# A change to a kernel

A Trainium2 kernel in raw Bass. Each change is traced through the code before it is run; then its result is given, and at the end why.

## The inputs

From the reference program:

~~~python
kernel_name = 'mk_gnn_preln_d2_gnn_r16_56b960'
~~~

The reference program's inputs, by name, type and shape:

~~~text
x: float32 [6250, 256]
src: int32 [100000]
dst: int32 [100000]
edge_weight1: float32 [100000, 1]
node_vec1: float32 [6250, 1]
L0_gnn_Wq: float32 [256, 256]
L0_gnn_bq: float32 [256]
L0_gnn_Wk: float32 [256, 256]
L0_gnn_bk: float32 [256]
L0_gnn_Wv: float32 [256, 256]
L0_gnn_bv: float32 [256]
L1_gnn_att_w1: float32 [513, 256]
L1_gnn_att_b1: float32 [256]
L1_gnn_att_w2: float32 [256, 1]
L1_gnn_att_b2: float32 [1]
L1_gnn_mlp_w1: float32 [256, 256]
L1_gnn_mlp_b1: float32 [256]
L1_gnn_mlp_w2: float32 [256, 256]
L1_gnn_mlp_b2: float32 [256]
~~~

## The kernel

This version passes the check below. Parts that the changes do not touch are left out, as marked.

~~~python
import itertools
import math
from contextlib import ExitStack
import concourse.bass as bass
from concourse import mybir
F32 = mybir.dt.float32
BF16 = mybir.dt.bfloat16
I32 = mybir.dt.int32
I16 = mybir.dt.int16
ALU = mybir.AluOpType
ACT = mybir.ActivationFunctionType
AX = mybir.AxisListType
P = 128
NODES, DIM, HEADS = 6250, 256, 8
DH = DIM // HEADS
EDGES = 100000
SPAN = 2
ROWS = P - 1
STRIPES = (slice(0, P - 16), slice(P - 16, ROWS))
NB = -(-NODES // ROWS)
NP_ = NB * ROWS
ET = -(-EDGES // (SPAN * P)) * SPAN
PAD_NODE = NP_ - 1
STEPS = -(-(ET + NB - 1) // 16) * 16
SCOL = -(-STEPS // P)
SP_ = SCOL * P
HD = DH + 1
AW = HEADS * HD
TW = DIM + 1
# ... lines 30 to 34 left out
G = 8
class Links:
    def __init__(self, eng, sem, base=0):
        self.eng, self.sem, self.base, self.n = eng, sem, base, 0
    def mark(self, ins):
        ins.then_inc(self.sem, 1)
        self.n += 1
    def wait(self, back=0):
        self.eng.wait_ge(self.sem, self.base + (self.n - back))
class Mem:
    pass
class Stage(ExitStack):
# ... lines 47 to 53 left out
    def gather_sem(self, m, name):
        return m.ctx.enter_context(self.nc.semaphore(f"{self.tag}_{name}"))
# ... lines 56 to 67 left out
def bcast(ap, n):
    return ap.unsqueeze(2).to_broadcast([ap.shape[0], ap.shape[1], n])
# ... lines 70 to 102 left out
LOW, HIGH = 7, 17
# ... lines 104 to 110 left out
    b, last = t >> (level - LOW), (ET - 1) >> (level - LOW)
    return 1.0 if b % 2 == 1 or b == last else -1.0
def fill_signs(nc, m, pool, put):
    ln = Links(pool, put)
# ... lines 115 to 119 left out
    for level in LEVELS:
        row, size = m.sign[:, level - LOW - 1, :], 1 << (level - LOW)
# ... lines 122 to 128 left out
        odd = [t for t in range(ET) if want[t] != have[t]]
# ... lines 130 to 141 left out
class Products:
    HALF = RB // 2
    STATS = ((0, 4), (4, 8), (8, 12), (12, 16), (16, 20), (20, 20), (20, 23), (23, 26), (26, 28), (28, 30))
    UNITS = 7
    def __init__(self, nc, m, ctx):
        sb = lambda n, s, d=F32: ctx.enter_context(nc.sbuf_tensor(f"qkv_{n}", s, d))
        pb = lambda n, s: ctx.enter_context(nc.psum_tensor(f"qkv_{n}", s, F32))
        sem = ctx.sem
        self.nc, self.m, self.done, self.unit_at = nc, m, 0, 0
        slots, at = m.first_slots, [m.sign_words]
# ... lines 152 to 154 left out
        self.vec, self.rest = take(8)[0:96, :], take(8)[0:96, :]
        self.parts = take(12)[0:96, :].bitcast(BF16).rearrange("p (n c) -> p n c", c=8)
        self.ones3 = take(P // 2).bitcast(BF16)
        self.eps, m.odd, m.lane_i = take(1), take(1), take(1).bitcast(I32)
        assert at[0] <= FIRST_SLOT
        at[0] = FIRST_SLOT
        self.rows = take(2 * self.HALF * 2 * DIM).rearrange("p (n b d) -> p n b d", n=2, b=self.HALF)
# ... lines 162 to 182 left out
        for rows in STRIPES:
# ... lines 184 to 192 left out
        for rows in STRIPES:
# ... lines 194 to 210 left out
        V, parts = self.nc.vector, self.parts
        ln = Links(dve, self.split)
# ... lines 213 to 229 left out
        V = self.nc.vector
# ... lines 231 to 242 left out
    def product(self, bank, n, w):
        TE = self.nc.tensor
# ... lines 245 to 267 left out
    def stats(self, act, g, first, last):
        A, stat = self.nc.scalar, self.stat
        for s in range(first, last):
            kind, b = divmod(s, RB)
            row = self.x[:, g % 2, b, :]
# ... lines 273 to 304 left out
    def scalar(self, act, count):
        A = self.nc.scalar
        for u in range(self.unit_at, self.unit_at + count):
            n, part = divmod(u, self.UNITS)
# ... lines 309 to 311 left out
            elif part <= 4:
                g, j = n // RB + 1, n % RB
                first, last = self.STATS[j]
# ... lines 315 to 327 left out
class Order:
    def __init__(self, nc, m, ctx, tag, key_in, other_in, weighed, e):
        sb = lambda n, s, d: ctx.enter_context(nc.sbuf_tensor(f"{tag}_{n}", s, d))
        sem = lambda n: ctx.sem(f"{tag}_{n}")
        self.key_in, self.other_in, self.weighed, self.e = key_in, other_in, weighed, e
        self.W = 2 if weighed else 1
        SC = steps_cols(SPAN)
# ... lines 335 to 339 left out
        tail = m.low_tail.shape[1]
# ... lines 341 to 359 left out
def sort_both(nc, m, by_dst, by_src):
    with Stage(nc, "sorts") as ctx:
        sb = lambda n, s, d: ctx.enter_context(nc.sbuf_tensor(f"sort_{n}", s, d))
        pb = lambda n, s: ctx.enter_context(nc.psum_tensor(f"sort_{n}", s, F32))
        sem = ctx.sem
        guest = Products(nc, m, ctx)
        D = Order(nc, m, ctx, "by_dst", m.in_dst, m.in_src, False, by_dst)
        S = Order(nc, m, ctx, "by_src", m.in_src, m.in_dst, True, by_src)
        SC, N = steps_cols(SPAN), steps_cols(SPAN) * P * SPAN * P
# ... lines 369 to 380 left out
        part = sb("part", [P, 2, SC, SPAN, P], F32)
# ... lines 382 to 385 left out
        put, signed, made, w_zeroed = sem("put"), sem("signed"), sem("made"), sem("w_zeroed")
# ... lines 387 to 391 left out
        rows = lambda ap: ap.rearrange("p (j e) -> p j e", e=P)
# ... lines 393 to 395 left out
        with nc.Block() as block:
            @block.sync
            def _(sp):
# ... lines 399 to 443 left out
                for n, first in enumerate((P - 1, P + SPAN * P)):
                    ends = D.e.marks[0:1, first:first + N].rearrange("o (j s x) -> s (o j) x", s=P, x=SPAN * P)
# ... lines 446 to 468 left out
            def _(dve):
# ... lines 470 to 480 left out
                first = Links(dve, made)
# ... lines 482 to 506 left out
                def network(o, between):
# ... lines 508 to 549 left out
                    def in_rows(size, mirrored, from_psum=None):
                        half = size // 2
# ... lines 552 to 611 left out
                def finish(o, step):
                    ln, sm, stp, blk_i = ln_of[o], sm_of[o], o.stp, o.blk_i
                    tile, block, lift, off = (stp[:, j, 0:SC] for j in range(4))
# ... lines 615 to 725 left out
            def _(pe):
# ... lines 727 to 758 left out
                def turn_parts(o, to, rows_of):
                    for i in range(SPAN):
                        spot = place(to, SPAN, i, SC)
# ... lines 762 to 789 left out
            def _(act):
                A = nc.scalar
                lm = Links(act, S.w_moved)
                def copy(w, n, s):
                    act.wait_ge(S.wv, 2 * s)
                    A.copy(w[(s + 1) % 2][:, 0:n], w[s % 2][:, 0:n]).then_inc(S.w_copied, 1)
# ... lines 796 to 885 left out
        self.eng, self.ns, self.ln = eng, ns, ln
# ... lines 887 to 898 left out
def mid_stage(nc, m):
    with Stage(nc, "mid") as ctx:
        sb = lambda n, s, d=F32: ctx.enter_context(nc.sbuf_tensor(f"mid_{n}", s, d))
        pb = lambda n, s: ctx.enter_context(nc.psum_tensor(f"mid_{n}", s, F32))
        sem = ctx.sem
        HALF = RB // 2
        wts, bias = sb("wts", [P, 2, 2, DIM]), sb("bias", [P, DIM])
# ... lines 906 to 909 left out
        ln_st = sb("ln", [P, 2, 5, RB])
# ... lines 911 to 925 left out
        exists = lambda g: 0 <= g < ROUNDS
        NEGM, VAR, ROOT, RSTD, SHIFT = range(5)
        L_ = lambda g, j: ln_st[:, g % 2, j, :]
        STEPS_, HELD = ROUNDS + 3, 6
        with nc.Block() as block:
# ... lines 931 to 1100 left out
            def _(act):
# ... lines 1102 to 1104 left out
                def norm(g, first):
# ... lines 1106 to 1112 left out
                    for b in (first, first + 1):
                        A.activation(hm[:, g % 2, b, 0:DIM], x_of(g)[:, b, :], ACT.Relu, scale=L_(g, RSTD)[:, b:b + 1],
                                     bias=L_(g, SHIFT)[:, b:b + 1]).then_inc(normed, 1)
# ... lines 1116 to 1212 left out
def fin_stage(nc, m):
    with Stage(nc, "fin") as ctx:
        sb = lambda n, s, d=F32: ctx.enter_context(nc.sbuf_tensor(f"fin_{n}", s, d))
        pb = lambda n, s: ctx.enter_context(nc.psum_tensor(f"fin_{n}", s, F32))
        sem = ctx.sem
        HALF = RB // 2
        wts = sb("wts", [P, 2, 2, DIM])
        vec, rest = sb("vec", [64, 8]), sb("rest", [64, 8])
        parts = sb("parts", [64, 3, 8], BF16)
        bias = sb("bias", [P, 2 * DIM], BF16)
# ... lines 1223 to 1225 left out
        row = sb("row", [P, 8, NB])
# ... lines 1227 to 1244 left out
        LATE = 11
# ... lines 1246 to 1252 left out
        with nc.Block() as block:
            @block.sync
            def _(sp):
# ... lines 1256 to 1275 left out
                for n in range(2 * ROUNDS):
                    sp.wait_ge(sum_in, n + 1)
                    first, whole = n * HALF * ROWS, min((n + 1) * HALF * ROWS, NODES) // ROWS * ROWS
# ... lines 1279 to 1288 left out
            def _(dve):
# ... lines 1290 to 1392 left out
                def residual(n):
                    g, half = divmod(n, 2)
# ... lines 1395 to 1422 left out
            @block.scalar
            def _(act):
# ... lines 1425 to 1431 left out
                def evacuate(n, to, pt_half, turned, evac, proj):
# ... lines 1433 to 1435 left out
                    A.copy(to[:, n % 4].rearrange("p c n -> p (c n)"), pt[:, 2 * pt_half + n % 2, 0:2 * P]).then_inc(evac, 1)
# ... lines 1437 to 1455 left out
                def time_parts(n):
                    at = slice(n * HALF, (n + 1) * HALF)
                    act.wait_ge(yy_in, (n + 1) * HALF)
                    A.activation(y[:, at, 0], YY[:, at], ACT.Sqrt, bias=one).then_inc(y0_in, 1)
                def angles(g):
# ... lines 1461 to 1463 left out
                    A.activation(tmp[:, 3, :], tmp[:, 2, :], ACT.Exp, bias=m.neg_ln2[:, 0:1])
                    A.activation(tmp[:, 4, :], tmp[:, 2, :], ACT.Exp, bias=m.neg_ln2[:, 0:1], scale=-1.0).then_inc(answer, 1)
# ... lines 1466 to 1468 left out
                A.activation(S_(5), S_(2), ACT.Ln, bias=one).then_inc(answer, 1)
                asked()
                A.activation(S_(10), S_(10), ACT.Sqrt).then_inc(answer, 1)
                for p in range(SLOTS + 5):
# ... lines 1473 to 1481 left out
                    if n >= 0:
                        if chain_of(n) is not None:
# ... lines 1484 to 1494 left out
            @block.tensor
            def _(pe):
                T = nc.tensor
                pe.wait_ge(made, 4)
                pe.wait_ge(bias_in, 16)
                def turn(n, rows, pt_half, turned, evac):
                    if n >= 2:
                        pe.wait_ge(evac, n - 1)
                    for c in range(2):
                        last = T.transpose(pt[:, 2 * pt_half + n % 2, c * P:(c + 1) * P], rows[:, c * P:(c + 1) * P], m.ident[:, :])
                    last.then_inc(turned, 1)
                def project(n, bank, hT_, layer, proj):
                    T.matmul(bank, ones3[:, :], bias[:, layer * DIM:(layer + 1) * DIM], start=True, stop=False)
                    for c in range(2):
                        last = T.matmul(bank, hT_[:, n % 4, c, :], wts[:, layer, c, :], start=False, stop=(c == 1))
# ... lines 1510 to 1522 left out
                        pe.wait_ge(silu_in, n // 2 + 1)
                        turn(n, sl[:, n % 4], 1, turned2, evac2)
                    n = p - 5
                    if 0 <= n < NB:
                        pe.wait_ge(evac2, n + 1)
                        if n >= 2:
                            pe.wait_ge(o_in, n - 1)
                        project(n, p2[:, n % 2, 0:DIM], sT, 1, proj2)
class Starts:
    def __init__(self, eng, tag, off, top, most=G):
        self.eng, self.off, self.top = eng, off, top
# ... lines 1534 to 1541 stand in the diff
SUPER = ET // SPAN + NB - 1
SG = G // SPAN
WSTEPS = P // HEADS
WG = WSTEPS // G
WINDOWS = SUPER * SPAN // WSTEPS
AGROUPS = WINDOWS * WG
RING, SLOTS = 5, 6
LAG = WG + 1
BODY = RING * WG
AROUNDS = AGROUPS // BODY
assert ET % SPAN == 0 and WINDOWS * WSTEPS == SUPER * SPAN and AROUNDS * BODY == AGROUPS and WG == 2
class Turn:
    def __init__(self, i, h):
        self.i, self.h = i, h
        self.static = isinstance(i, int)
    def plus(self, d):
        q, h = divmod(self.h + d, BODY)
        return Turn(self.i + q if q else self.i, h)
    def exists(self):
        return not self.static or 0 <= self.n < AGROUPS
    @property
    def n(self):
        return self.i * BODY + self.h
    @property
    def window(self):
        return self.i * (BODY // WG) + self.h // WG
    @property
    def slot(self):
        return self.h % RING
    @property
    def wslot(self):
        return self.h // WG
    def turns(self, places):
        return self.i * (BODY // places) + self.h // places + 1
def each_turn(eng, period, extra):
    for i in range(AROUNDS):
        for h in range(BODY):
            period(Turn(i, h))
    for h in range(extra):
        period(Turn(AROUNDS, h))
def attention(nc, m, edges):
    with Stage(nc, "at") as ctx:
        sb = lambda n, s, d=F32: ctx.enter_context(nc.sbuf_tensor(f"at_{n}", s, d))
        pb = lambda n, s: ctx.enter_context(nc.psum_tensor(f"at_{n}", s, F32))
        sem = ctx.sem
        SLOT = G * 2 * DIM
        spare = [m.low[:, n * SLOT:(n + 1) * SLOT] for n in range(3)] + [m.tab_c[:, n * SLOT:(n + 1) * SLOT] for n in range(2)]
        hotT = m.tab_c[:, 2 * SLOT:2 * SLOT + 2 * G * P].rearrange("p (t n) -> p t n", t=2)
        prod = m.tab_c[:, 2 * SLOT + 2 * G * P:2 * SLOT + 2 * G * P + G * DIM].rearrange("p (k d) -> p k d", d=DIM)
        COLS = BODY
        col = m.at_col
        hot = sb("hot", [P, 2, G, P])
        pv = sb("pv", [P, 2, G, HEADS, HD])
        sc = sb("sc", [P, WSTEPS, HEADS])
        pw = sb("pw", [P, BODY // WG, WSTEPS, HEADS])
# ... lines 1597 to 1603 stand in the diff
        runs = sb("runs", [P, 2, P])
        top, shifted = (rest[:, 1 + SUPER + n * P:1 + SUPER + (n + 1) * P] for n in range(2))
        carry, came = sb("carry", [HEADS, 2 * (WSTEPS + 2)]), sb("came", [P, 2])
        drop, first, scale = sb("drop", [HEADS, 1]), sb("first", [HEADS, P]), sb("scale", [HEADS, HEADS])
        fac = sb("fac", [P, HEADS])
        junk = sb("junk", [P, 2, WSTEPS])
        spare.append(sb("slot", [P, SLOT]))
# ... lines 1611 to 1628 stand in the diff
            w = t.plus(-WG)
            return w if w.exists() else None
        def window_before(t):
            if t.h % WG != 1:
                return None
            w = t.plus(-WG - 1)
            return w if w.exists() else None
        with nc.Block() as block:
            @block.sync
            def _(sp):
                def fetch_col(t):
                    if not t.exists() or t.static and t.n < PRE_GROUPS:
                        return
                    if t.plus(-COLS).exists():
                        sp.wait_ge(hot_in, t.plus(-COLS).n + 1)
                        sp.wait_ge(weighed, 2 * t.plus(-COLS).n + 2)
                    sp.dma_start(col[:, t.h, :, :], edges.cols[:, bass.ds(t.n * G, G), :]).then_inc(col_in[t.h], 16)
                def fetch_marks(t):
                    if t.plus(-2).exists():
                        sp.wait_ge(kx_in, t.plus(-2).n * SG + SG)
                    sp.dma_start(hotT[:, t.h % 2, :], edges.lk[:, bass.ds(t.n * (G * P), G * P)].to_broadcast([P, G * P])).then_inc(bc_in[t.h % 2], 16)
                def fetch(t):
                    fetch_col(t.plus(PRE_GROUPS + 1))
                    if not t.static or t.n:
                        fetch_marks(t)
                    if t.h % WG == 0:
                        if t.plus(-BODY).exists():
                            sp.wait_ge(readied, t.plus(-BODY).window * 3 + 3)
                        sp.dma_start(pens[:, t.wslot, :],
                                     edges.pens[bass.ds(t.window * WSTEPS, WSTEPS), :].unsqueeze(1).to_broadcast([WSTEPS, HEADS, PEN])).then_inc(pen_in[t.wslot], 16)
                        sp.dma_start(breaks[:, t.wslot, :, :],
                                     edges.pens[bass.ds(t.window * WSTEPS, WSTEPS), P + 1:P + 3].unsqueeze(0).to_broadcast([HEADS, WSTEPS, 2])).then_inc(pen_in[t.wslot], 16)
                fetch_marks(Turn(0, 0))
                sp.dma_start(off[:, :], edges.off[0:1, 0:SUPER]).then_inc(c_in, 16)
                sp.dma_start(blk[:, :], edges.blk[0:1, 0:1 + SUPER].to_broadcast([P, 1 + SUPER])).then_inc(c_in, 16)
                fetch_col(Turn(0, PRE_GROUPS))
                each_turn(sp, fetch, 0)
            @block.gpsimd
            def _(pool):
                def gather_rows(t):
# ... lines 1669 to 1673 left out
                        pool.wait_ge(m.late_lines, 16 * (4 + steps_cols(SPAN)))
                    pool.wait_ge(col_in[t.h], (t.i + 1) * 16)
                    pool.sem_inc(m.nothing, 1)
                    for k in range(done, G):
                        if k % (G // 2) == 0 and t.plus(-SLOTS).exists():
                            pool.wait_ge(weighed, 2 * t.plus(-SLOTS).n + 1 + k // (G // 2))
                            pool.sem_inc(m.nothing, 1)
                        pool.indirect_dma_start(out=ring[t.n % SLOTS][:, k, :], out_offset=None, in_=m.d_qv,
                                                in_offset=bass.IndirectOffsetOnAxis(ap=col[:, t.h, k, 0:1], axis=0)).then_inc(got[t.n % SLOTS], 16)
                each_turn(pool, gather_rows, 0)
            @block.tensor
# ... lines 1685 to 1692 stand in the diff
                    if p % 2 == 0:
                        starts.fetch(t.n * SG + p, 2)
                    at = starts.values(p % 2, 1)[0]
                    if p == 0:
                        pe.wait_ge(hotT_in, t.n + 1)
                    before = t.plus(-1)
                    if before.exists():
                        pe.wait_ge(mixed, before.n * SG + p + 1)
                    for k in range(SPAN):
                        last = TE.matmul(kx[:, p, k * DIM:(k + 1) * DIM], hotT[:, t.h % 2, (SPAN * p + k) * P:(SPAN * p + k + 1) * P],
                                         m.keys[:, bass.ds(at, DIM)], start=True, stop=True)
                    last.then_inc(kx_in, 1)
                def sums(t, p):
                    if not t.exists():
                        return
                    if p == 0:
                        pe.wait_ge(hot_in, t.n + 1)
# ... lines 1710 to 1723 stand in the diff
                    if p == 0:
                        pe.wait_ge(scored, 2 * t.n)
                        if w.plus(-WG).exists():
                            pe.wait_ge(cleared, n)
                        TE.transpose(pT[:, 0:P], sc.rearrange("p k h -> p (k h)"), m.ident[:, :]).then_inc(t1_in, 1)
                    if p == 1:
                        pe.wait_ge(ended, n + 1)
                        if w.plus(-WG).exists():
                            pe.wait_ge(fac_in, n)
                        TE.matmul(ps[0:HEADS, 0:2 * WSTEPS], sel[:, :], ends.rearrange("p v k -> p (v k)"), start=True, stop=True).then_inc(m1_in, 1)
                    if p == 2:
                        pe.wait_ge(carried, 2 * n + 2)
                        both = carry[:, 0:2 * (WSTEPS + 2)].rearrange("h (v k) -> h v k", v=2)[:, :, 0:WSTEPS]
                        TE.matmul(ps[:, 4 * WSTEPS:6 * WSTEPS].rearrange("p (v k) -> p v k", v=2), selT.rearrange("h k g -> h (k g)"), both,
                                  start=True, stop=True).then_inc(m2_in, 1)
                    if p == 3:
                        pe.wait_ge(cleared, n + 1)
                        TE.transpose(ps[:, P:2 * P], shifted[:, :], m.ident[:, :]).then_inc(t2_in, 1)
                        pe.wait_ge(readied, 3 * n + 3)
                        TE.matmul(ps[:, 2 * P:2 * P + HEADS], first[:, :], scale[:, :], start=True, stop=True).then_inc(m3_in, 1)
                def period(t):
                    w, before = window_of(t), window_before(t)
                    old = t.plus(-LAG - 1)
                    for p in range(SG):
                        sums(old, p)
                        near(t if p < 2 else t.plus(1), (p + 2) % SG)
                        if w and p == 0:
                            chain(t, w, 0)
                        if w and p == 1:
                            chain(t, w, 1)
                        if w and p == 3:
                            chain(t, w, 2)
                        if before and p == 1:
                            chain(t, before, 3)
                near(Turn(0, 0), 0)
                near(Turn(0, 0), 1)
                each_turn(pe, period, LAG + 1)
            @block.scalar
# ... lines 1762 to 1783 stand in the diff
                    n = w.window
                    act.wait_ge(m3_in, n + 1)
                    act.wait_ge(t2_in, n + 1)
                    if w.plus(-BODY).exists():
# ... lines 1788 to 1794 stand in the diff
                        return
                    act.wait_ge(p_in, t.window + 1)
# ... lines 1797 to 1810 stand in the diff
                halves = m.ident[:, :].rearrange("p (k h) -> p k h", h=HEADS)
                V.tensor_reduce(pick[:, :], halves, axis=AX.X, op=ALU.add).then_inc(made, 1)
                V.tensor_reduce(sel[:, :], halves.rearrange("p k h -> p h k"), axis=AX.X, op=ALU.add).then_inc(made, 1)
                V.tensor_copy(selT[:, :, :], m.ident[0:HEADS, 0:HEADS].unsqueeze(1).to_broadcast([HEADS, WSTEPS, HEADS])).then_inc(made, 1)
# ... lines 1815 to 1825 stand in the diff
                    if half == 0:
                        dve.wait_ge(p_in, t.window + 1)
                        if t.plus(-2).exists():
                            dve.wait_ge(out_in, t.plus(-2).n * SG + SG)
                    k = slice(half * (G // 2), (half + 1) * (G // 2))
# ... lines 1831 to 1843 stand in the diff
                    if p == 0:
                        dve.wait_ge(got[t.n % SLOTS], (t.n // SLOTS + 1) * (16 * G))
                    if p % 2 == 0 and t.plus(-1).exists():
                        dve.wait_ge(scored, 2 * t.n - 1 + p // 2)
                    dve.wait_ge(kx_in, t.n * SG + p + 1)
                    V.tensor_tensor(prod[:, SPAN * p:SPAN * p + SPAN, :], ring[t.n % SLOTS][:, SPAN * p:SPAN * p + SPAN, 0:DIM],
                                    kx[:, p, :].rearrange("p (a d) -> p a d", a=SPAN), ALU.mult).then_inc(mixed, 1)
                def score(t, half):
                    if not t.exists():
                        return
                    k = slice(half * (G // 2), (half + 1) * (G // 2))
                    k0 = (t.h % WG) * G + half * (G // 2)
                    dve.wait_ge(mixed, t.n * SG + (half + 1) * (SG // 2))
                    if t.h % WG == 0 and half == 0 and t.plus(-1).exists():
# ... lines 1858 to 1871 stand in the diff
                    dve.wait_ge(pen_in[w.wslot], (w.i + 1) * 32)
                    dve.wait_ge(t1_in, n + 1)
                    V.tensor_tensor_scan(runs[:, 0, :], pen[:, 0:P], pT[:, 0:P], -BIG, ALU.add, ALU.max).then_inc(ran, 1)
                    V.tensor_tensor_scan(runs[:, 1, ::-1], pen[:, 1:P + 1][:, ::-1], pT[:, 0:P][:, ::-1], -BIG, ALU.add, ALU.max).then_inc(ran, 1)
                    dve.wait_ge(ran, 4 * n + 2)
                    V.tensor_tensor(ends[:, :, :], pick[:, :].unsqueeze(1).to_broadcast([P, 2, WSTEPS]),
                                    bcast(runs.rearrange("p v e -> p (v e)")[:, P - 1:P + 1], WSTEPS), ALU.mult).then_inc(ended, 1)
                def carries(w):
                    n = w.window
                    dve.wait_ge(m1_in, n + 1)
                    if w.plus(-WG).exists():
                        dve.wait_ge(taken, n)
                    at = lambda v: ps[0:HEADS, v * WSTEPS:(v + 1) * WSTEPS]
                    V.tensor_tensor_scan(carry[:, HEAD0 + 1:HEAD0 + 1 + WSTEPS], breaks[:, w.wslot, :, 0], at(0), carry[:, HEAD0:HEAD0 + 1], ALU.add, ALU.max).then_inc(carried, 1)
                    V.tensor_tensor_scan(carry[:, TAIL0 - 1:TAIL0 - 1 + WSTEPS][:, ::-1], breaks[:, w.wslot, ::-1, 1], at(1)[:, ::-1], -BIG, ALU.add, ALU.max).then_inc(carried, 1)
                def maxima(w):
                    n = w.window
                    pen = pens[:, w.wslot, :]
                    dve.wait_ge(m2_in, n + 1)
# ... lines 1891 to 1893 left out
                    V.tensor_scalar(first[:, :], m.ramp[0:HEADS, :], pen[0:HEADS, P + 3:P + 4], None, ALU.is_equal).then_inc(readied, 1)
                    dve.wait_ge(came_in, 2 * n + 1)
                    V.tensor_tensor_scan(runs[:, 0, :], pen[:, 0:P], pT[:, 0:P], came[:, 0:1], ALU.add, ALU.max).then_inc(ran, 1)
                    dve.wait_ge(came_in, 2 * n + 2)
                    V.tensor_tensor_scan(runs[:, 1, ::-1], pen[:, 1:P + 1][:, ::-1], pT[:, 0:P][:, ::-1], came[:, 1:2], ALU.add, ALU.max).then_inc(ran, 1)
                    dve.wait_ge(ran, 4 * n + 4)
                    V.tensor_tensor(top[:, :], runs[:, 0, :], runs[:, 1, :], ALU.max).then_inc(topped, 1)
                    dve.wait_ge(topped, n + 1)
                    V.tensor_tensor(shifted[:, :], pT[:, 0:P], top[:, :], ALU.subtract).then_inc(cleared, 1)
                    V.scalar_tensor_tensor(drop[:, :], carry[:, HEAD0:HEAD0 + 1], pen[0:HEADS, 0:1], top[0:HEADS, 0:1], ALU.add, ALU.subtract).then_inc(readied, 1)
                    dve.wait_ge(readied, 3 * n + 2)
                    V.tensor_scalar(scale[:, :], m.ident[0:HEADS, 0:HEADS], drop[:, 0:1], None, ALU.mult).then_inc(readied, 1)
                    V.tensor_copy(carry[:, HEAD0:HEAD0 + 1], carry[:, HEAD0 + WSTEPS:HEAD0 + WSTEPS + 1]).then_inc(taken, 1)
# ... lines 1907 to 1921 stand in the diff
                            weigh(ready, 0)
                        else:
                            score(t, p // 2)
                        if w and p == 0:
                            runs_alone(w)
                        if w and p == 2:
# ... lines 1928 to 1933 stand in the diff
        super().__init__(eng, ns, ln)
        self.m = m
    def do(self, ins):
        self.ln.mark(ins)
        self.ln.wait()
        self.eng.sem_inc(self.m.nothing, 1)
XB = DIM + 2
XW = XB + DIM
def messages(nc, m, edges):
    with Stage(nc, "ms") as ctx:
        sb = lambda n, s, d=F32: ctx.enter_context(nc.sbuf_tensor(f"ms_{n}", s, d))
        pb = lambda n, s: ctx.enter_context(nc.psum_tensor(f"ms_{n}", s, F32))
        sem = ctx.sem
        PAIRS, DSLOT, LATE = 10, G * TW, WG + 2
        far = m.area[:, 0:PAIRS * SPAN * XW].rearrange("p (k c) -> p k c", c=XW)
        rest = [PAIRS * SPAN * XW]
        more = sb("more", [P, (RING - 1) * DSLOT])
        def rest_of_area(n):
            rest[0] += n
            assert rest[0] <= m.area.shape[1] - 2 * NB
            return m.area[:, rest[0] - n:rest[0]]
# ... lines 1955 to 1961 left out
        off = rest_of_area(SUPER // 2)[0:1].bitcast(I16)
        SQ, AL, FARM = (given[:, v] for v in range(3))
        DD, Q, E, A, R, ROOT, U, NN, EX, Z, LN, S, OWN = (work[:, v, :] for v in range(13))
        T, DEN, FLAG = Q, DD, U
        hotT = sb("hotT", [P, 2, G * P])
        near_no = sb("near_no", [P, 2, G * P], I16)
        hot = sb("hot", [P, G, P])
        blk = hot.rearrange("p k n -> p (k n)")[:, 0:1 + SUPER]
        keep = sb("keep", [P, SUPER])
# ... lines 1971 to 1973 left out
        near_a = pb("near_a", [P, 4, 512])
        near_c = pb("near_c", [P, 2, 512])
        out = pb("out", [P, 2, 512])
        no_in, point_in = [sem(f"no_in{h}") for h in range(2)], [sem(f"point_in{h}") for h in range(2)]
        col_in = [sem(f"col_in{h}") for h in range(BODY)]
        got = [ctx.gather_sem(m, f"got{h}") for h in range(PAIRS)]
        (c_in, made, hotT_in, near_in, apart, copied, squared, v_in, silu_in, al_in, dv, ab_in, root_in, nn_in, norm_in, ex_in, z_in, ln_in,
         rden_in, a_in, pl, c_ready, weighted, out_in, summed) = (sem(n) for n in (
             "c_in", "made", "hotT_in", "near_in", "apart", "copied", "squared", "v_in", "silu_in", "al_in", "dve", "ab_in", "root_in", "nn_in",
             "norm_in", "ex_in", "z_in", "ln_in", "rden_in", "a_in", "pool", "c_ready", "weighted", "out_in", "summed"))
# ... lines 1984 to 1988 left out
        def pair_before(t, p, back):
            q, r = divmod(p - back, SG)
# ... lines 1991 to 1996 left out
        def got_rows(eng, t, p):
            uses = t.i * (BODY * SG // PAIRS) + (t.h * SG + p) // PAIRS + 1
            eng.wait_ge(got[far_slot(t, p)], uses * (16 * SPAN))
        with nc.Block() as block:
            @block.sync
            def _(sp):
                def fetch_col(t):
                    if not t.exists():
                        return
                    old = t.plus(-BODY)
                    if old.exists():
                        sp.wait_ge(weighted, old.n * G + G)
                    sp.dma_start(col[:, t.h, :, :], edges.cols[:, bass.ds(t.n * G, G), :]).then_inc(col_in[t.h], 16)
                def fetch_near(t):
                    if not t.exists():
                        return
                    for rows in STRIPES:
                        sp.dma_start(near_no[rows, t.h % 2, :],
                                     edges.lk[:, bass.ds(t.n * (G * P), G * P)].to_broadcast([rows.stop - rows.start, G * P])).then_inc(no_in[t.h % 2], 16)
                def fetch(t):
                    fetch_col(t.plus(4))
                    sp.wait_ge(hotT_in, t.n + 1)
                    fetch_near(t.plus(2))
                    sp.dma_start(hotT[ROWS:P, t.h % 2, :], edges.w[0:1, bass.ds(t.n * (G * P), G * P)]).then_inc(point_in[t.h % 2], 16)
                fetch_col(Turn(0, 0))
                fetch_near(Turn(0, 0))
                fetch_near(Turn(0, 1))
                sp.dma_start(off, edges.off[0:1, 0:SUPER]).then_inc(c_in, 16)
                sp.dma_start(blk, edges.blk[0:1, 0:1 + SUPER].to_broadcast([P, 1 + SUPER])).then_inc(c_in, 16)
                sp.dma_start(r_aw2, m.in_aw2.rearrange("n o -> o n").to_broadcast([P, DIM])).then_inc(c_in, 16)
                sp.dma_start(nb2[:, :], m.in_ab2.unsqueeze(0).to_broadcast([P, 1])).then_inc(c_in, 16)
                sp.dma_start(m.tab_c[ROWS:P].rearrange("o (b d) -> o b d", d=TW)[:, :, 0:DIM],
                             m.in_aw1[2 * DIM:2 * DIM + 1, :].unsqueeze(1).to_broadcast([1, NB, DIM])).then_inc(c_in, 16)
                for h in range(1, 4):
                    fetch_col(Turn(0, h))
                each_turn(sp, fetch, 0)
            @block.gpsimd
            def _(pool):
                GP = nc.gpsimd
                PER = 10
                def reach(sem, value):
                    pool.wait_ge(sem, value)
                    pool.sem_inc(m.nothing, 1)
                def gather(t, p, k):
                    if not t.exists():
                        return
                    if k == 0:
                        if p == 0:
                            reach(col_in[t.h], (t.i + 1) * 16)
# ... lines 2046 to 2048 left out
                    pool.indirect_dma_start(out=far_rows(t, p)[:, k, :], out_offset=None, in_=m.d_xr,
                                            in_offset=bass.IndirectOffsetOnAxis(ap=col[:, t.h, SPAN * p + k, 0:1], axis=0)).then_inc(got[far_slot(t, p)], 16)
# ... lines 2051 to 2106 left out
            def _(pe):
                TE = nc.tensor
# ... lines 2109 to 2149 left out
                def period(t):
                    old = t.plus(-LATE)
# ... lines 2152 to 2215 left out
            def _(dve):
                V = nc.vector
                PER = 13
                def differences(t, p):
# ... lines 2220 to 2223 left out
                    bank = SPAN * (p % 2)
# ... lines 2225 to 2235 left out
                def hot_rows(t, p):
                    if not t.exists():
                        return
                    if p == 0:
                        dve.wait_ge(c_ready, t.window + 1)
                    if t.plus(-1).exists():
                        dve.wait_ge(out_in, t.plus(-1).n * SG + p + 1)
                    for k in (SPAN * p, SPAN * p + 1):
                        at = (t.h % WG) * G + k
                        V.tensor_scalar(hot[:, k, :], m.ramp[:, :], col[:, t.h, k, 1:2].bitcast(F32), cs[:, t.wslot, at:at + 1],
                                        ALU.is_equal, ALU.mult).then_inc(weighted, 1)
                def attention_sums(t, p):
# ... lines 2248 to 2251 left out
                    for k in range(SPAN):
                        row = far_rows(t, p)[:, k, XB:XW]
                        V.tensor_tensor_reduce(out=row, in0=row, in1=r_aw2, scale=1.0, scalar=0.0, op0=ALU.mult, op1=ALU.add,
                                               accum_out=AL[:, t.wslot, k0 + k:k0 + k + 1]).then_inc(al_in, 1)
                def add(t, p, at):
                    if not t.exists():
                        return
                    n = t.n * SG + p
                    dve.wait_ge(out_in, n + 1)
                    row = m.acc_l1[:, bass.ds(at, TW)]
                    if p or t.plus(-1).exists():
                        dve.wait_ge(summed, n)
                    V.scalar_tensor_tensor(row, row, keep[:, bass.ds(n, 1)], out[:, p % 2, 0:TW], ALU.mult, ALU.add).then_inc(summed, 1)
# ... lines 2265 to 2308 left out
                def period(t):
                    w, old = window_of(t), t.plus(-LATE)
# ... lines 2311 to 2340 left out
def program(nc, ins, out):
# ... lines 2342 to 2345 left out
    with ExitStack() as ctx:
        sb = lambda n, s, d=F32: ctx.enter_context(nc.sbuf_tensor(n, s, d))
# ... lines 2348 to 2351 left out
        m.minus, m.minus_lane = sb("minus", [P, 1]), sb("minus_lane", [P, 1])
        m.ones, m.ident, m.neg_ln2 = sb("ones", [P, P]), sb("ident", [P, P]), sb("neg_ln2", [P, 1])
# ... lines 2354 to 2357 left out
        m.area = sb("area", [P, AREA])
        m.acc_l0, m.keys = m.area[:, 0:NB * AW], m.area[:, AW:AREA]
# ... lines 2360 to 2367 left out
        with ExitStack() as early:
            sb_early = lambda n, s, d=F32: early.enter_context(nc.sbuf_tensor(n, s, d))
            SC = steps_cols(SPAN)
# ... lines 2371 to 2377 left out
            for tag, e, weighed, span, stride in (("by_dst", by_dst, False, SPAN, AW), ("by_src", by_src, True, SPAN, TW)):
                W, steps = 2 if weighed else 1, steps_cols(span) * P
# ... lines 2380 to 2391 left out
        m.tab_c = sb("tab_c", [P, TAB])
# ... lines 2393 to 2408 left out
        elif name in ("src", "dst"):
# ... lines 2410 to 2421 left out
~~~

## The check

Each version is built for the chip and then run in the instruction-level simulator with its race detector on. The run must end, and the outputs must be finite and agree with the reference within bounds. A version can fail by a data race, a semaphore race, a deadlock, NaN or inf, wrong values, a read of memory that it has not written, or a refusal by the build. The simulator fills memory that was never written with NaN and refuses most reads of bytes that still belong to an earlier tile. The race detector takes semaphore waits and drains, with what follows from them, as order. Queue order serves between TensorE's matmuls and transposes, except in the row-tile case below; on another engine it does not order a compute instruction's write after an earlier compute instruction's read, whatever the distance. It also counts as data races, when nothing orders them, two engines on one PSUM bank and 32-partition quadrant, reads included; two matmuls from different row tiles of one tiling mode into one bank and quadrant; and two Pool instructions in which different Q7 cores both read or both write the same 16 partitions, the cores being counted from each operand's start partition. A wait on an engine's compute instruction covers its earlier compute instructions. Most reads of SBUF or PSUM bytes last written under another tensor's name are refused, padding included.

## Change 1, to the kernel above

~~~diff
--- before.py
+++ after.py
@@ -1534,8 +1534,8 @@
         self.regs = [eng.alloc_register(name=f"{tag}_start{j}") for j in range(most)]
     def fetch(self, at, n):
         self.eng.load(self.regs[0:n], self.off[0:1, bass.ds(at, n)])
-    def values(self, first, n):
-        return [self.eng.snap(r, min_val=0, max_val=self.top) for r in self.regs[first:first + n]]
+    def values(self, first, n, top=None):
+        return [self.eng.snap(r, min_val=0, max_val=self.top if top is None else top) for r in self.regs[first:first + n]]
     def load(self, at, n):
         self.fetch(at, n)
         return self.values(0, n)
@@ -1597,7 +1597,9 @@
         pens = sb("pens", [P, BODY // WG, PEN])
         off = sb("off", [1, SUPER], I16)
         rest = m.low[:, 3 * SLOT:]
-        blk, keep = rest[:, 0:1 + SUPER], m.tab_c[:, 2 * SLOT + 2 * G * P + G * DIM:][:, 0:SUPER]
+        blk, tail = rest[:, 0:1 + SUPER], m.tab_c[:, 2 * SLOT + 2 * G * P + G * DIM:]
+        keep = tail[:, SUPER:SUPER + WINDOWS]
+        pe_spots, act_spots = blk[0:1, 0:SUPER].bitcast(I16), tail[0:1, 0:SUPER].bitcast(I16)
         sel, selT, pick = sb("sel", [P, HEADS]), sb("selT", [HEADS, WSTEPS, HEADS]), sb("pick", [P, WSTEPS])
         ends = sb("ends", [P, 2, WSTEPS])
         breaks = sb("breaks", [HEADS, BODY // WG, WSTEPS, 2])
@@ -1611,18 +1613,23 @@
         assert len(spare) == SLOTS
         ring = [t.rearrange("p (k c) -> p k c", c=2 * DIM) for t in spare]
         kx = pb("kx", [P, 4, 512])
-        out = pb("out", [P, 2, 512])
+        out = pb("out", [P, 2, 512]).rearrange("p b n -> p (b n)")
+        CLEAR, OUT_TOP = 510, 512
+        zeros = sb("zeros", [P, P], BF16)
         pT = pb("pT", [P, 512])
         ps = pb("ps", [P, 512])
         bc_in = [sem(f"bc_in{h}") for h in range(2)]
         col_in = m.at_col_in
         pen_in = [sem(f"pen_in{h}") for h in range(BODY // WG)]
         got = m.at_got
-        (c_in, made, hotT_in, hot_in, z_in, kx_in, mixed, scored, weighed, out_in, summed, t1_in, ran, ended, m1_in, carried, m2_in,
+        (c_in, made, hotT_in, hot_in, z_in, kx_in, mixed, scored, weighed, out_in, kept, opened, spot, spotted, t1_in, ran, ended, m1_in, carried, m2_in,
          came_in, topped, cleared, readied, taken, t2_in, m3_in, far_rows, far_cols, p_in, fac_in, rescaled) = (sem(n) for n in (
-             "c_in", "made", "hotT_in", "hot_in", "z_in", "kx_in", "mixed", "scored", "weighed", "out_in", "summed", "t1_in", "ran",
+             "c_in", "made", "hotT_in", "hot_in", "z_in", "kx_in", "mixed", "scored", "weighed", "out_in", "kept", "opened", "spot", "spotted", "t1_in", "ran",
              "ended", "m1_in", "carried", "m2_in", "came_in", "topped", "cleared", "readied", "taken", "t2_in", "m3_in", "far_rows",
              "far_cols", "p_in", "fac_in", "rescaled"))
+        STEPS = WG * SG
+        def step_of(t, p):
+            return divmod(t.n * SG + p, STEPS)
         def window_of(t):
             if t.h % WG:
                 return None
@@ -1685,8 +1692,28 @@
             def _(pe):
                 TE = nc.tensor
                 pe.wait_ge(c_in, 32)
-                pe.wait_ge(made, 7)
+                pe.wait_ge(made, 8)
                 starts = Starts(pe, "at_pe", off, (NB - 1) * AW, 2)
+                spots = Starts(pe, "at_pe_spot", pe_spots, (NB - 1) * AW, 2 * SG)
+                others = Starts(pe, "at_pe_other", act_spots, OUT_TOP, SG)
+                def go_on(t, p):
+                    if not t.exists():
+                        return
+                    w, j = step_of(t, p)
+                    if p == 0:
+                        if t.n == 0:
+                            pe.wait_ge(spotted, 1)
+                        spots.fetch(t.n * 2 * SG, 2 * SG)
+                        others.fetch(t.n * 2 * SG, SG)
+                    if j == 0:
+                        pe.wait_ge(rescaled, w + 1)
+                        bank, old = spots.values(p, 1, OUT_TOP)[0], spots.values(SG + p, 1)[0]
+                        TE.matmul(out[:, bass.ds(bank, AW)], m.ident[:, :], m.acc_l0[:, bass.ds(old, AW)], start=True, stop=False)
+                        return
+                    begin, close = (out[:, CLEAR:][:, bass.ds(at, 2)] for at in (spots.values(SG + p, 1, OUT_TOP)[0], others.values(p, 1)[0]))
+                    pe.wait_ge(kept, w * STEPS + j - 1)
+                    TE.matmul(begin, zeros[:, :], zeros[:, 0:2], start=True, stop=False)
+                    TE.matmul(close, zeros[:, :], zeros[:, 0:2], start=False, stop=True).then_inc(opened, 1)
                 def near(t, p):
                     if not t.exists():
                         return
@@ -1710,14 +1737,13 @@
                         pe.wait_ge(z_in, t.n + 1)
                     if p % 2 == 0:
                         pe.wait_ge(weighed, 2 * t.n + p // 2 + 1)
-                    if p >= 2:
-                        pe.wait_ge(summed, t.n * SG + p - 1)
-                    elif t.plus(-1).exists():
-                        pe.wait_ge(summed, t.plus(-1).n * SG + p + 3)
+                    go_on(t, p)
+                    at = spots.values(p, 1, OUT_TOP)[0]
+                    ends = step_of(t, p)[1] == STEPS - 1
                     for k in range(SPAN):
                         j = SPAN * p + k
-                        last = TE.matmul(out[:, p % 2, 0:AW], hot[:, t.h % 2, j, :], pv[:, t.h % 2, j].rearrange("p h d -> p (h d)"),
-                                         start=(k == 0), stop=(k == SPAN - 1))
+                        last = TE.matmul(out[:, bass.ds(at, AW)], hot[:, t.h % 2, j, :], pv[:, t.h % 2, j].rearrange("p h d -> p (h d)"),
+                                         start=False, stop=(ends and k == SPAN - 1))
                     last.then_inc(out_in, 1)
                 def chain(t, w, p):
                     n = w.window
@@ -1762,22 +1788,45 @@
             def _(act):
                 A = nc.scalar
                 one = m.ones[:, 0:1]
+                spots = Starts(act, "at_act_spot", act_spots, OUT_TOP, 2 * SG)
+                def keep_block(t, p):
+                    if not t.exists():
+                        return
+                    w, j = step_of(t, p)
+                    if p == 0:
+                        if t.n == 0:
+                            act.wait_ge(spotted, 1)
+                        spots.fetch(t.n * 2 * SG, 2 * SG)
+                    if j == 0:
+                        if w == 0:
+                            return
+                        act.wait_ge(out_in, w * STEPS)
+                    else:
+                        act.wait_ge(opened, w * (STEPS - 1) + j)
+                    A.copy(m.acc_l0[:, bass.ds(spots.values(SG + p, 1, (NB - 1) * AW)[0], AW)],
+                           out[:, bass.ds(spots.values(p, 1)[0], AW)]).then_inc(kept, 1)
+                def far_columns(t):
+                    if not t.exists():
+                        return
+                    act.wait_ge(bc_in[t.h % 2], t.turns(2) * 16)
+                    A.activation(hotT[:, t.h % 2, :], hotT[:, t.h % 2, :], ACT.Abs, bias=m.minus_lane[:, 0:1]).then_inc(far_cols, 1)
                 def hot_columns(t):
                     if not t.exists():
                         return
-                    act.wait_ge(bc_in[t.h % 2], t.turns(2) * 16)
-                    A.activation(hotT[:, t.h % 2, :], hotT[:, t.h % 2, :], ACT.Abs, bias=m.minus_lane[:, 0:1]).then_inc(far_cols, 1)
                     act.wait_ge(far_cols, t.n + 1)
                     A.activation(hotT[:, t.h % 2, :], hotT[:, t.h % 2, :], ACT.Relu, scale=-1.0, bias=one).then_inc(hotT_in, 1)
-                def hot_rows(t):
+                def hot_rows(t, half):
                     if not t.exists():
                         return
-                    act.wait_ge(col_in[t.h], (t.i + 1) * 16)
-                    if t.plus(-2).exists():
-                        act.wait_ge(out_in, t.plus(-2).n * SG + SG)
-                    for k in range(G):
+                    if half == 0:
+                        act.wait_ge(col_in[t.h], (t.i + 1) * 16)
+                        if t.plus(-2).exists():
+                            act.wait_ge(out_in, t.plus(-2).n * SG + SG)
+                    for k in range(half * (G // 2), (half + 1) * (G // 2)):
                         A.activation(hot[:, t.h % 2, k, :], m.ramp[:, :], ACT.Abs, scale=-1.0,
                                      bias=col[:, t.h, k, 1:2].bitcast(F32)).then_inc(far_rows, 1)
+                    if half == 0:
+                        return
                     act.wait_ge(far_rows, t.n * G + G)
                     A.activation(hot[:, t.h % 2], hot[:, t.h % 2], ACT.Relu, scale=-1.0, bias=one).then_inc(hot_in, 1)
                 def weights(w):
@@ -1788,7 +1837,7 @@
                         act.wait_ge(weighed, 2 * (w.plus(-BODY).n + WG))
                     A.activation(pw[:, w.wslot].rearrange("p k h -> p (k h)"), ps[:, P:2 * P], ACT.Exp, scale=SCORE).then_inc(p_in, 1)
                     if w.plus(-WG).exists():
-                        act.wait_ge(summed, w.plus(-WG).n * SG + 1)
+                        act.wait_ge(rescaled, n)
                     A.activation(fac[:, :], ps[:, 2 * P:2 * P + HEADS], ACT.Exp, scale=SCORE).then_inc(fac_in, 1)
                 def weight_sums(t):
                     if not t.exists():
@@ -1797,14 +1846,24 @@
                     k0 = (t.h % WG) * G
                     A.copy(pv[:, t.h % 2, :, :, DH], pw[:, t.wslot, k0:k0 + G, :]).then_inc(z_in, 1)
                 def period(t):
+                    ready, old = t.plus(-LAG), t.plus(-LAG - 1)
+                    keep_block(old, 0)
+                    far_columns(t.plus(1))
                     hot_columns(t.plus(1))
+                    keep_block(old, 1)
+                    hot_rows(ready, 0)
                     w = window_before(t)
                     if w:
                         weights(w)
-                    hot_rows(t.plus(-LAG))
-                    weight_sums(t.plus(-LAG))
+                    keep_block(old, 2)
+                    hot_rows(ready, 1)
+                    weight_sums(ready)
+                    keep_block(old, 3)
+                far_columns(Turn(0, 0))
                 hot_columns(Turn(0, 0))
                 each_turn(act, period, LAG + 1)
+                act.wait_ge(out_in, AGROUPS * SG)
+                A.copy(m.acc_l0[:, (NB - 1) * AW:NB * AW], out[:, (NB - 1) % 2 * 512:][:, 0:AW]).then_inc(kept, 1)
             @block.vector
             def _(dve):
                 V = nc.vector
@@ -1815,11 +1874,40 @@
                 V.memset(carry[:, :], -BIG).then_inc(made, 1)
                 V.memset(m.area[:, 0:DIM], 0.0).then_inc(made, 1)
                 V.memset(m.area.rearrange("p (b a) -> p b a", a=AW)[:, :, DIM:AW], 0.0).then_inc(made, 1)
+                V.memset(zeros[:, :], 0.0).then_inc(made, 1)
+                V.memset(out, 0.0).then_inc(made, 1)
                 dve.wait_ge(c_in, 32)
-                V.tensor_tensor(keep[:, :], blk[:, 1:1 + SUPER], blk[:, 0:SUPER], ALU.is_equal).then_inc(made, 1)
-                dve.wait_ge(made, 7)
-                starts = Starts(dve, "at_dve", off, (NB - 1) * AW, SG)
+                first_steps = lambda at: blk[:, at:at + SUPER].rearrange("p (w j) -> p w j", j=STEPS)[:, :, 0]
+                V.tensor_tensor(keep, first_steps(1), first_steps(0), ALU.is_equal).then_inc(made, 1)
+                dve.wait_ge(made, 9)
+                starts = Starts(dve, "at_dve", off, (NB - 1) * AW, 1)
                 HEAD0, TAIL0 = 0, WSTEPS + 2
+                def work_out_spots():
+                    ln = Links(dve, spot)
+                    rows = pv.rearrange("p t k h d -> p (t k h d)")[0:1]
+                    bank, other, begin, same = (rows[:, n * SUPER:(n + 1) * SUPER] for n in range(4))
+                    odd = rows[:, 4 * SUPER:5 * SUPER].bitcast(I32)
+                    part = lambda ap, v: ap.rearrange("o (g v j) -> o g v j", v=2, j=SG)[:, :, v, :]
+                    steps = lambda ap: ap.rearrange("o (g j) -> o g j", j=SG)
+                    ln.mark(V.tensor_copy(odd, blk[0:1, 1:1 + SUPER]))
+                    ln.mark(V.tensor_tensor(same, blk[0:1, 1:1 + SUPER], blk[0:1, 0:SUPER], ALU.is_equal))
+                    ln.wait()
+                    ln.mark(V.tensor_single_scalar(odd, odd, 1, ALU.bitwise_and))
+                    ln.wait()
+                    ln.mark(V.tensor_scalar(bank, odd, 512.0, None, ALU.mult))
+                    ln.mark(V.tensor_scalar(other, odd, -512.0, 512.0, ALU.mult, ALU.add))
+                    ln.mark(V.tensor_tensor(begin, odd, same, ALU.not_equal))
+                    ln.mark(V.tensor_scalar(part(act_spots, 1), steps(off[0:1, :]), float(-AW), 0.0, ALU.add, ALU.max))
+                    ln.wait()
+                    ln.mark(V.tensor_copy(part(pe_spots, 0), steps(bank)))
+                    ln.mark(V.tensor_scalar(part(pe_spots, 1), steps(begin), 512.0, None, ALU.mult))
+                    ln.mark(V.tensor_copy(part(act_spots, 0), steps(other)))
+                    ln.wait()
+                    ln.mark(V.tensor_copy(part(pe_spots, 1)[:, ::WG, 0], steps(off[0:1, :])[:, ::WG, 0]))
+                    ln.mark(V.tensor_copy(part(act_spots, 0)[:, WG::WG, 0], steps(bank)[:, WG - 1:AGROUPS - 1:WG, SG - 1]))
+                    ln.mark(V.tensor_copy(part(act_spots, 1)[:, WG::WG, 0], steps(off[0:1, :])[:, WG - 1:AGROUPS - 1:WG, SG - 1]))
+                    ln.wait()
+                    dve.sem_inc(spotted, 1)
                 def weigh(t, half):
                     if not t.exists():
                         return
@@ -1831,13 +1919,13 @@
                     k0 = (t.h % WG) * G + half * (G // 2)
                     V.tensor_tensor(pv[:, t.h % 2, k, :, 0:DH], ring[t.n % SLOTS][:, k, DIM:2 * DIM].rearrange("p k (h d) -> p k h d", d=DH),
                                     pw[:, t.wslot, k0:k0 + G // 2, :].unsqueeze(3).to_broadcast([P, G // 2, HEADS, DH]), ALU.mult).then_inc(weighed, 1)
-                def rescale(t, at):
+                def rescale(t):
+                    starts.fetch(t.n * SG, 1)
                     dve.wait_ge(fac_in, t.window + 1)
-                    block_at = m.acc_l0[:, bass.ds(at, AW)].rearrange("p (h d) -> p h d", d=HD)
-                    if t.plus(-1).exists():
-                        dve.wait_ge(summed, t.n * SG)
-                    V.tensor_tensor(block_at, block_at, bcast(fac[:, :], HD), ALU.mult).then_inc(rescaled, 1)
-                    dve.wait_ge(rescaled, t.window + 1)
+                    if t.window:
+                        dve.wait_ge(kept, t.window * STEPS)
+                    block = m.acc_l0[:, bass.ds(starts.values(0, 1)[0], AW)].rearrange("p (h d) -> p h d", d=HD)
+                    V.scalar_tensor_tensor(block, block, keep[:, t.window:t.window + 1], bcast(fac[:, :], HD), ALU.mult, ALU.mult).then_inc(rescaled, 1)
                 def mult(t, p):
                     if not t.exists():
                         return
@@ -1858,14 +1946,6 @@
                         dve.wait_ge(t1_in, t.window)
                     V.tensor_reduce(sc[:, k0:k0 + G // 2, :].rearrange("p k h -> p (k h)"), prod[:, k, :].rearrange("p k (h d) -> p (k h) d", d=DH),
                                     axis=AX.X, op=ALU.add).then_inc(scored, 1)
-                def add(t, p, at):
-                    if not t.exists():
-                        return
-                    dve.wait_ge(out_in, t.n * SG + p + 1)
-                    row = m.acc_l0[:, bass.ds(at[p], AW)]
-                    if p or t.plus(-1).exists():
-                        dve.wait_ge(summed, t.n * SG + p)
-                    V.scalar_tensor_tensor(row, row, keep[:, bass.ds(t.n * SG + p, 1)], out[:, p % 2, 0:AW], ALU.mult, ALU.add).then_inc(summed, 1)
                 def runs_alone(w):
                     n = w.window
                     pen = pens[:, w.wslot, :]
@@ -1907,15 +1987,10 @@
                 def period(t):
                     w, before = window_of(t), window_before(t)
                     ready, old = t.plus(-LAG), t.plus(-LAG - 1)
-                    at = None
-                    if old.exists():
-                        starts.fetch(old.n * SG, SG)
-                        at = starts.values(0, SG)
                     for p in range(SG):
                         mult(t, p)
                         if p == 0 and old.exists() and old.h % WG == 0:
-                            rescale(old, at[0])
-                        add(old, p, at)
+                            rescale(old)
                         if p == 0:
                             weigh(old, 1)
                         elif p == 2:
@@ -1928,6 +2003,8 @@
                             carries(w)
                         if before and p == 0:
                             maxima(before)
+                    if t.n == 0:
+                        work_out_spots()
                 each_turn(dve, period, LAG + 1)
 class PoolSmall(Small):
     def __init__(self, m, eng, ns, ln):
~~~

### Trace

1. Hunks in order.
- `Starts.values` gains `top`.
- `keep` shrinks to WINDOWS columns at `tail[:, SUPER:]`; `pe_spots` overlays `blk` row 0 and `act_spots` overlays `tail` row 0, both int16.
- `out` is flattened to [P, 1024]; `zeros` is added; `summed` gives way to `kept`, `opened`, `spot`, `spotted`; a local `STEPS` is set.
- PE: `made` wait 8, `go_on`, and sums accumulate across steps with `start=False`.
- ACT: `keep_block`, split `hot_rows`/`hot_columns`, `rescaled` wait in `weights`, a final copy.
- DVE: two memsets, new `keep`, `work_out_spots`, new `rescale`; `add` is gone.

2. Constants. NB=50, AW=264, ET=782, SUPER=440, WINDOWS=55, AGROUPS=110, SG=4, local STEPS=8, LAG=3. The tail starts at 8192+2048+2048=12288. `messages` views `tab_c` row 127 as NB*TW=12850, so the tail has 562 columns and `keep` ends at 495. The spots need 880 int16 = 440 words each, which fits. `zeros` costs 256 bytes per partition, and PSUM is unchanged.

3. `made`: pick, sel, selT, carry, area, area = 6, zeros 7, out 8, keep 9. PE waits 8, which covers both new memsets; DVE waits 9. The counts agree.

4. Is the spots scratch safe? `rows` is `pv` partition 0, 2200 of 4224 words. The first `pv` writers wait on `p_in`, which follows `m3_in`, and that follows `readied` from DVE `maxima`, issued after period 0. `pe_spots` overwrites `blk` row 0 only after `ln.wait()` has covered the two reads of `blk`. Strided fixes: `[:, WG::WG, 0]` has 54 entries, and `WG-1:AGROUPS-1:WG` gives 1,3..107, also 54. Each fix follows an `ln.wait()`. Closed.

5. `kept` counts. Window 0 gives 7 (j=0 returns), later windows 8. Before step (w,j), j>=1: 8w+j-1, equal to `w * STEPS + j - 1`. After the j=0 copy of window w: 8w, equal to the wait in `rescale`. `opened`: 7 per window, and the wait `w * (STEPS - 1) + j` is 7w+j. At w=54, j=7: opened 385, kept wait 438. Consistent.

6. Written bits. For a new block, `begin` = 512*(odd != 0), the current bank: the tiny `start=True` matmul clears its bits, and the first sum overwrites. For the same block, `begin` is the other bank; only bits go, data stays, as the Trainium skill's PSUM page states. `close` ends the other bank's group. At j=0 the identity matmul loads the rescaled block. Columns 510..511 lie beyond 264. Taking `blk` as carrying the block parity (its producer is left out), the last block, 49, is in bank 1, as the final copy reads.

7. PSUM bank against ACT. ACT reads the other bank after `opened`; PE next touches that bank only in the next `go_on`, behind `kept`, or at j=0 behind `rescaled`, which waited `kept` 8w. Different banks otherwise. Closed.

8. Deadlock, even period t, old=t-4. ACT `keep_block(old,0)` needs `out_in` 8w from PE period t-1. DVE `rescale` needs `kept` 8w and `fac_in` from period t-1. PE `sums(old,0)` then proceeds. Odd t: PE p=1 reaches `chain(t, before, 3)` with only `kept` of step 0 pending, which ACT issues first; `weights` then runs, and `keep_block(old,2)` follows, which `sums(old,3)` needs. `near(t+1,0)` needs `hot_columns(t+1)`, issued after `keep_block(old,0)`. No cycle appears.

9. Keys overlay. `acc_l0` block b covers keys block b-1. Near reads for block b-1 precede the sums whose `out_in` or `opened` gates the write. Closed. The identity load reads block b times keep 0: finite keys, or the zeroed columns for block 0. New operands: fp32 ident against fp32 `acc_l0`, bf16 zeros against bf16 zeros, fp32 output, 264 columns in one bank. `scalar_tensor_tensor` has all inputs at partition 0.

10. Does each ACT write of `acc_l0` order against the previous ACT write of the same bytes? Destinations: j>=1 writes `max(off - AW, 0)`; j=0 writes `off` of the previous window's last step. Within a window, keep j+1 waits `opened`, behind which PE waited `kept` through j, so the repeated write of block b-1 is ordered. For b>=1, keep (w,7) writes block b-1 and keep (w+1,0) writes block b: disjoint.

11. Block 0 is different, since `float(-AW), 0.0, ALU.add, ALU.max` turns -264 into 0. A block has about 127*16=2032 edges on average; 256 per super tile puts tile 7 still in block 0 once block 0 holds more than 1792. So step 7 should be in block 0 for evenly drawn edges. Keep (0,7) copies bank 1 (zeros) to columns 0..263, after `opened` 7. Keep (1,0) copies bank 0 (the real partial sum) to columns 0..263, after `act.wait_ge(out_in, w * STEPS)` = 8.

12. Does `out_in` 8 carry completion of keep (0,7)? It comes from PE `sums` of group 1, p=3, whose `go_on` waited `kept` 0*8+7-1=6. Keep (0,7) is the seventh increment. Nothing between waits `kept` 7: in ACT order keep (0,7) ends period 5 and keep (1,0) opens period 6, with only a register fetch and the `out_in` wait between. Two adjacent ACT writes to the same 264 columns therefore have no semaphore or drain between them. `rescale` waits `kept` 8, which covers both but does not order them with each other.

13. Would ACT's queue serve as order? The check counts semaphore waits and drains, and grants queue order only to TensorE. The Trainium skill's ScalarE and PSUM pages call the queue strict FIFO, which speaks of issue; the skill does not say that it orders two writes. If the detector accepts in-order writes, the values are right, as the real sum lands last.

14. Weighing. Counts, banks, bits, indices and the wait graph close. The one open place is the write-after-write on `acc_l0` block 0 between keep (0,7) and keep (1,0), independent of schedule once step 7 is in block 0. The forecast is a data race there, with some doubt whether a same-queue pair of writes is counted.

Verdict before the run: it fails with a data race (chance of passing: 45 in 100).

### Result

The version failed with a data race.

~~~text
RaceCondition: Single-core race (core 0)
WRITE(area) without proper synchronization with prior op WRITE(area) which is Activation instruction #531, but this WRITE is only synchronized with Activation instructions through #528.
Prior Instruction I-26865 : ACT TensorCopy out=[dt.float32@area_set:R[Activation_tmp_26872][[13464, 128], [1, 264]]] in=[dt.float32@at_out_set:R[Activation_tmp_26868][[1024, 128], [1, 264]]]  update:S[at_kept]++1
Current Instruction I-26880 : ACT TensorCopy out=[dt.float32@area_set:R[Activation_tmp_26887][[13464, 128], [1, 264]]] in=[dt.float32@at_out_set:R[Activation_tmp_26883][[1024, 128], [1, 264]]]  update:S[at_kept]++1
~~~

## Trying a fix

Step 12 found it: prior ACT copy #531 is keep (0,7), and the current write is keep (1,0). The covered #528 is the last Abs behind the `far_rows` wait; Relu #529 and the `z_in` copy #530 follow. The j=0 branch needs a wait for `kept` 8w-1.

~~~diff
--- before.py
+++ after.py
@@ -1802,4 +1802,5 @@
                             return
                         act.wait_ge(out_in, w * STEPS)
+                        act.wait_ge(kept, w * STEPS - 1)
                     else:
                         act.wait_ge(opened, w * (STEPS - 1) + j)
~~~

Before keep (w,0), `kept` stands at 7 + 8(w-1) = 8w-1, so the wait covers keep (w-1,7) exactly. Those increments come from earlier ACT copies whose `opened` waits PE meets without keep (w,0), so no cycle arises. Its own increment follows the wait. The final copy goes to block 49, disjoint from keep (54,7). What remains is a hidden fault later in the run, such as wrong spots or values from the left-out producer of `blk`. Chance of passing: 85 in 100.

The patched version passed the check.

The run confirms that one wait in the j=0 branch closes the race and that the check then finds no second fault; the patched version was not run on a chip. It cures the fault, giving up only the overlap of the two copies at a window boundary, also where their blocks differ. The forecast's "whose `opened` waits" is not true of all: earlier j=0 copies wait for `out_in`. No other place needs mending.

## Why change 1 failed

The deciding rule is the stated check: outside TensorE, queue order does not order a write after an earlier one, so two ACT copies that can share an address need a wait or an explicit drain between them. In the kernel before the change, DVE's `add` wrote these columns, each call after the first behind `dve.wait_ge(summed, t.n * SG + p)`. For a chip, the Trainium skill's PSUM page calls ScalarE's queue strict FIFO; whether the pair could do harm there is unsettled.

The trace in hindsight. The forecast was right, and steps 10 to 12 decided it. Step 8 is loosely worded in "with only `kept` of step 0 pending": at odd t, old is odd, so p=0 is j=4, and `sums(old,1)` waits for `kept` 8w+4; its conclusion stands. The result settles step 13's doubt: the detector does not accept ACT queue order between two writes. Step 13 also names a wrong source: strict FIFO comes from the PSUM and TensorE pages, not the ScalarE page. Step 6 rested on a left-out `blk` producer and step 11 on an average of 16 edges per node; the patched version's pass agrees with step 6.

To carry over. When an accumulator's write-back moves to an engine other than TensorE with computed destinations, list which copies can share an address, clamped values included, and check that a wait or an explicit drain puts the later copy of each such pair after the earlier one, above all where the wait changes at a window boundary.
